# A change to a kernel

A Trainium2 kernel in raw Bass. Each change is traced through the code before it is run; then its result is given, and at the end why.

## The inputs

From the reference program:

~~~python
kernel_name = 'mk_seq_preln_d1_jaxref_r8_476f52'
_drawn_inputs = setup_inputs
def setup_inputs(seed: int=0):
    np.random.seed(seed)
    _w = jnp.asarray
    def _L0_attn_setup():
        import jax, jax.numpy as jnp
        import numpy as np
        D_MODEL = 256
        GN_EPS = 1e-05
        key = jax.random.key(seed)
        ks = jax.random.split(key, 6)
        B, T, D = (4, 256, D_MODEL)
        s = 1.0 / np.sqrt(D)
        return {'x': jax.random.normal(ks[0], (B, T, D), dtype=jnp.float32), 'Wr': jax.random.normal(ks[1], (D, D), dtype=jnp.float32) * s, 'Wk': jax.random.normal(ks[2], (D, D), dtype=jnp.float32) * s, 'Wv': jax.random.normal(ks[3], (D, D), dtype=jnp.float32) * s, 'Wo': jax.random.normal(ks[4], (D, D), dtype=jnp.float32) * s, 'decay': jnp.ones((D,), dtype=jnp.float32) * 0.99, 'gn_weight': jnp.ones((D,), dtype=jnp.float32), 'gn_bias': jnp.zeros((D,), dtype=jnp.float32)}
    _L0_attn_in = _L0_attn_setup()
    def _L0_ffn_setup():
        import jax, jax.numpy as jnp
        import numpy as np
        B, S, D, H = (8, 512, 256, 640)
        def ternarize_weight(w):
            abs_mean = jnp.maximum(jnp.mean(jnp.abs(w)), 1e-05)
            thr = 0.7 * abs_mean
            one = jnp.ones((), dtype=w.dtype)
            q = jnp.where(w > thr, one, jnp.where(w < -thr, -one, jnp.zeros((), dtype=w.dtype)))
            return w + jax.lax.stop_gradient(q * abs_mean - w)
        key = jax.random.key(seed)
        k1, k2, k3 = jax.random.split(key, 3)
        x = jax.random.normal(k1, (B, S, D), dtype=jnp.float32)
        w_fc = jax.random.normal(k2, (H, D), dtype=jnp.float32) / np.sqrt(D).astype(np.float32)
        w_proj = jax.random.normal(k3, (D, H), dtype=jnp.float32) / np.sqrt(H).astype(np.float32)
        return {'x': x, 'w_fc': w_fc, 'w_proj': w_proj}
    _L0_ffn_in = _L0_ffn_setup()
    _d = {'L0_attn_x': _L0_attn_in['x'], 'L0_attn_Wr': _L0_attn_in['Wr'], 'L0_attn_Wk': _L0_attn_in['Wk'], 'L0_attn_Wv': _L0_attn_in['Wv'], 'L0_attn_Wo': _L0_attn_in['Wo'], 'L0_attn_decay': _L0_attn_in['decay'], 'L0_attn_gn_weight': _L0_attn_in['gn_weight'], 'L0_attn_gn_bias': _L0_attn_in['gn_bias'], 'L0_ffn_w_fc': _L0_ffn_in['w_fc'], 'L0_ffn_w_proj': _L0_ffn_in['w_proj']}
    _x0 = _d['L0_attn_x']
    _d['L0_attn_x'] = jax.random.normal(jax.random.fold_in(jax.random.key(seed), 1), (8, 256, 256), dtype=_x0.dtype)
    del _x0
    return _d
def setup_inputs(seed=0):
    import zlib
    import numpy as np
    out = dict(_drawn_inputs(seed))
    spreads = {'L0_attn_decay': (0.9900000095367432, 0.2),
     'L0_attn_gn_weight': (1.0, 0.2),
     'L0_attn_gn_bias': (0.0, 0.1)}
    factors = {}
    for name, (base, spread) in spreads.items():
        noise = np.random.default_rng([zlib.crc32(name.encode()), seed]).standard_normal(out[name].shape)
        drawn = base * np.exp(spread * noise) if base else spread * noise
        out[name] = jnp.asarray(drawn.astype(out[name].dtype))
    for name, factor in factors.items():
        out[name] = (out[name] * factor).astype(out[name].dtype)
    return out
~~~

## The kernel

This version passes the check below. Parts that the changes do not touch are left out, as marked.

~~~python
import numpy as np
import concourse.bass as bass
from concourse import mybir
from contextlib import ExitStack
P = 128
def decay_block_kernel(nc, x, w_qkv, w_out, columns, w_fc, w_proj, out):
    F32, F16, U32 = mybir.dt.float32, mybir.dt.float16, mybir.dt.uint32
    ALU, ACT, AX = mybir.AluOpType, mybir.ActivationFunctionType, mybir.AxisListType
    D = 256
    NB = 8
    T = x.shape[1] // NB // D * P
    CD, CT = D // P, T // P
    N = CT * D
    H = w_fc.shape[1] // CD
    CH = H // P
    assert T == D and N == 512
    EPS = 1e-5
    EXPONENT = 0x7F800000
    X_SCALE = 2.0 ** 8
    Z_MAX = float(np.sqrt(T * D))
    W_SCALE = 2.0 ** 14
    H_SCALE = 2.0 ** -1
    WARM_UP = (9, 1, 4)
    ATTENTION_LOOP = (3, NB - 2)
    FFN_LOOP = (2, NB - 2)
    PAIRS = [(0, 2), (2, 4), (4, CH)]
    ctx = ExitStack()
    with ctx:
        def sb(name, shape, dt):
            return ctx.enter_context(nc.sbuf_tensor(name, shape, dt))
        def sem(name):
            return ctx.enter_context(nc.semaphore(name))
# ... lines 33 to 66 left out
        f_q = sb("f_q", [P, 2, CD * H], F16)
        f_m2 = sb("f_m2", [P, 1], F32)
        f_unscale = sb("f_unscale", [P, 1], F32)
        x_all = sb("x_all", [P, NB * N], F32)
# ... lines 71 to 98 left out
        h_sq = sb("h_sq", [P, CH * T], F32)
        h_hi = [sb(f"h_hi{n}", [P, CH * T], F16) for n in range(2)]
        h_lo = [sb(f"h_lo{n}", [P, CH * T], F16) for n in range(2)]
        ffn_out = sb("ffn_out", [P, N], F32)
        bank = [ctx.enter_context(nc.psum_tensor(f"bank_{n}", [P, 512], F32))
                for n in ("turn", "k", "v", "r", "y", "o", "h0", "h1")]
        b_turn, b_k, b_v, b_r, b_y, b_o = bank[:6]
# ... lines 106 to 110 left out
        in_fc, in_proj, stored = sem("in_fc"), sem("in_proj"), sem("stored")
# ... lines 112 to 121 left out
        ln_step = [sem("ln1_step"), sem("ln2_step")]
        ln_coef_ready = [sem("ln1_coef_ready"), sem("ln2_coef_ready")]
        xn_ready = [sem("xn1_ready"), sem("xn2_ready")]
        turned = [sem("turned1"), sem("turned2")]
        xhi_ready = [sem("xhi1_ready"), sem("xhi2_ready")]
        xlo_ready = [sem("xlo1_ready"), sem("xlo2_ready")]
        k_ready, v_ready, r_ready = sem("k_ready"), sem("v_ready"), sem("r_ready")
        kw_ready, u_ready, scan_ready = sem("kw_ready"), sem("u_ready"), sem("scan_ready")
        gate_ready, o_ready = sem("gate_ready"), sem("o_ready")
        gn_sums_ready = sem("gn_sums_ready")
        gn_spread, gn_step, gn_var_ready, gn_coef_step, gn_coef_ready = sem("gn_spread"), sem("gn_step"), sem("gn_var_ready"), sem("gn_coef_step"), sem("gn_coef_ready")
        z_ready, zhi_ready, zlo_ready = sem("z_ready"), sem("zhi_ready"), sem("zlo_ready")
        y_ready, x2_ready = sem("y_ready"), sem("x2_ready")
        h_ready, relu_ready, hsq_ready, hhi_ready, hlo_ready = sem("h_ready"), sem("relu_ready"), sem("hsq_ready"), sem("hhi_ready"), sem("hlo_ready")
        hlo_last_ready = sem("hlo_last_ready")
        ffn_ready, ffn_sb_ready, out_ready = sem("ffn_ready"), sem("ffn_sb_ready"), sem("out_ready")
        block = ctx.enter_context(nc.Block())
        def need(eng, s, value):
            if not isinstance(value, int) or value > 0:
                eng.wait_ge(s, value)
        def live(b):
            return not isinstance(b, int) or 0 <= b < NB
        def rows(b, tile=0, tiles=CT):
            if isinstance(b, int):
                return x_all[:, b * N + tile * D:b * N + (tile + tiles) * D]
            return x_all[:, bass.ds(b * N + tile * D, tiles * D)]
        def parts(buffer, b, chunk=0, chunks=CD):
            if isinstance(b, int):
                return buffer[:, (b * CD + chunk) * T:(b * CD + chunk + chunks) * T]
            return buffer[:, bass.ds((b * CD + chunk) * T, chunks * T)]
        def part_tile(buffer, b, chunk, tile):
            at = (b * CD + chunk) * T + tile * P
            return buffer[:, at:at + P] if isinstance(b, int) else buffer[:, bass.ds(at, P)]
        def group(b, chunk=0, chunks=CD):
            return parts(o_all, b, chunk, chunks)
        def run_slots(eng, attention_slot, ffn_slot):
            if attention_slot:
                for i in range(ATTENTION_LOOP[0]):
                    attention_slot(i)
                with eng.Fori(*ATTENTION_LOOP) as i:
                    attention_slot(i)
                for i in range(ATTENTION_LOOP[1], NB):
                    attention_slot(i)
            for j in range(FFN_LOOP[0]):
                ffn_slot(j, j % 2)
            with eng.Fori(FFN_LOOP[0] // 2, FFN_LOOP[1] // 2) as pair:
                ffn_slot(2 * pair, 0)
                ffn_slot(2 * pair + 1, 1)
            for j in range(FFN_LOOP[1], NB + 1):
                ffn_slot(j, j % 2)
        @block.sync
        def _(sp):
            sp.dma_start(x_all[:, 0:N], x[:, 0:N]).then_inc(in_x[0], 16)
            for w in range(3):
                sp.dma_start(w_raw[:, w, :], w_qkv[:, w * CD * D:(w + 1) * CD * D]).then_inc(in_wqkv[w], 16)
            sp.dma_start(x_all[:, N:2 * N], x[:, N:2 * N]).then_inc(in_x[1], 16)
            sp.dma_start(w_raw[:, 3, :], w_out).then_inc(in_wout, 16)
            sp.dma_start(x_all[:, 2 * N:3 * N], x[:, 2 * N:3 * N]).then_inc(in_x[2], 16)
            sp.dma_start(f_raw[:, 0, :], w_fc).then_inc(in_fc, 16)
            sp.dma_start(f_raw[:, 1, :], w_proj).then_inc(in_proj, 16)
            sp.dma_start(x_all[:, 3 * N:NB * N], x[:, 3 * N:NB * N]).then_inc(in_x[3], 16)
            def ffn_slot(j, _):
                b = j - 1
                if live(b):
                    need(sp, out_ready, b + 1)
                    where = out[:, b * N:(b + 1) * N] if isinstance(b, int) else out[:, bass.ds(b * N, N)]
                    sp.dma_start(where, rows(b)).then_inc(stored, 16)
            run_slots(sp, None, ffn_slot)
            sp.wait_ge(stored, 16 * NB)
        @block.tensor
        def _(pe):
            def turn(n, b):
                pe.wait_ge(xn_ready[n], CT * (b + 1))
                if n == 1 and isinstance(b, int) and b == 0:
                    pe.wait_ge(xlo_ready[0], NB)
                else:
                    need(pe, xlo_ready[n], b)
                for c in range(CD):
                    for t in range(CT):
                        last = nc.tensor.transpose(b_turn[:, c * T + t * P:c * T + (t + 1) * P],
                                                   xn[n][:, t * D + c * P:t * D + (c + 1) * P], ident[:])
                last.then_inc(turned[n], 1)
            def project(w, b, dst, ready):
                first = isinstance(b, int) and b == 0
                if first:
                    pe.wait_ge(whi_ready, w + 1)
                for e in range(CD):
                    terms = [(wp, xp, c) for wp, xp in ((w_hi, xt_hi[0]), (w_hi, xt_lo[0]), (w_lo, xt_hi[0]))
                             for c in range(CD)]
                    for j, (wp, xp, c) in enumerate(terms):
                        if first and e == 0 and j == 2 * CD:
                            pe.wait_ge(wlo_ready, w + 1)
                        last = nc.tensor.matmul(dst[:, e * T:(e + 1) * T], wp[:, w, c * D + e * P:c * D + (e + 1) * P],
                                                parts(xp, b, c, 1), start=(j == 0), stop=(j == len(terms) - 1))
                last.then_inc(ready, 1)
            def project_k(b):
                pe.wait_ge(xlo_ready[0], b + 1)
                need(pe, kw_ready, b)
                project(0, b, b_k, k_ready)
            def project_v(b):
                need(pe, u_ready, b)
                project(1, b, b_v, v_ready)
            def project_r(b):
                need(pe, gate_ready, b)
                project(2, b, b_r, r_ready)
            def spread_group_stats(b):
                pe.wait_ge(gn_sums_ready, 2 * (b + 1))
                need(pe, gn_step, b)
                nc.tensor.matmul(b_o[:, 0:2], mean_mat[:], gn_sums[:], start=True, stop=True).then_inc(gn_spread, 1)
            def output_product(b):
                pe.wait_ge(zlo_ready, b + 1)
                if y_bank(b) is b_y:
                    need(pe, x2_ready, b)
                for t in range(CT):
                    terms = [(zp, wp, c) for c in range(CD)
                             for zp, wp in ((z_hi, w_hi), (z_hi, w_lo), (z_lo, w_hi))]
                    for j, (zp, wp, c) in enumerate(terms):
                        last = nc.tensor.matmul(y_bank(b)[:, t * D:(t + 1) * D], part_tile(zp, b, c, t),
                                                wp[:, 3, c * D:(c + 1) * D], start=(j == 0), stop=(j == len(terms) - 1))
                last.then_inc(y_ready, 1)
            def hidden_product(b):
                pe.wait_ge(xlo_ready[1], b + 1)
                if isinstance(b, int) and b == 0:
                    pe.wait_ge(fq_ready, CH)
                    pe.wait_ge(kw_ready, NB)
                for p, (h0, h1) in enumerate(PAIRS):
                    need(pe, relu_ready, 3 * b + p - 2)
                    for h in range(h0, h1):
                        terms = [(xp, c) for c in range(CD) for xp in (xt_hi[1], xt_lo[1])]
                        for j, (xp, c) in enumerate(terms):
                            last = nc.tensor.matmul(b_h[p][:, (h - h0) * T:(h - h0 + 1) * T],
                                                    f_q[:, 0, c * H + h * P:c * H + (h + 1) * P], parts(xp, b, c, 1),
                                                    start=(j == 0), stop=(j == len(terms) - 1))
                    last.then_inc(h_ready, 1)
            def last_product(b, n):
                pe.wait_ge(hlo_ready, 2 * (b + 1))
                pe.wait_ge(hlo_last_ready, b + 1)
                need(pe, ffn_sb_ready, b)
                if isinstance(b, int) and b == 0:
                    pe.wait_ge(fq_ready, 2 * CH)
                    pe.wait_ge(gn_step, NB)
                for t in range(CT):
                    terms = [(hp, h) for h in range(CH) for hp in (h_hi[n], h_lo[n])]
                    for j, (hp, h) in enumerate(terms):
                        last = nc.tensor.matmul(b_o[:, t * D:(t + 1) * D], hp[:, h * T + t * P:h * T + (t + 1) * P],
                                                f_q[:, 1, h * D:(h + 1) * D], start=(j == 0), stop=(j == len(terms) - 1))
                last.then_inc(ffn_ready, 1)
            def turn_weight_max(step, first, count):
                pe.wait_ge(wmax_ready, step)
                nc.tensor.transpose(bank[7][0:count, 0:P], w_max[:, first:first + count], ident[:]).then_inc(wmax_turned, 1)
            def spread_weight_max(step, count):
                pe.wait_ge(wdiag_ready, step)
                nc.tensor.matmul(bank[7][:, P:P + count], ones[0:count, :], w_max_diag[0:count, 4 * step - 4:4 * step - 4 + count],
                                 start=True, stop=True).then_inc(wmax_spread, 1)
            def spread_ffn_sums():
                pe.wait_ge(fsum_ready, 2)
                nc.tensor.matmul(bank[6][:, 256:258], ones[:], f_sum[:], start=True, stop=True).then_inc(fsum_spread, 1)
            def attention_slot(i):
                at = i if isinstance(i, int) else None
                if at == 0:
                    project_k(i)
                if live(i + 1):
                    turn(0, i + 1)
                else:
                    turn(1, 0)
                if at != 0:
# ... lines 288 to 300 left out
                if at == 2:
                    pe.wait_ge(wlo_ready, 4)
            def ffn_slot(j, n):
                at = j if isinstance(j, int) else None
                if live(j):
                    hidden_product(j)
                if at == 1:
                    spread_group_stats(NB - 1)
                if live(j + 1):
                    turn(1, j + 1)
                if at == 0:
                    output_product(NB - 3)
                if live(j - 1):
                    last_product(j - 1, 1 - n)
                if at == 1:
                    output_product(NB - 2)
                    output_product(NB - 1)
            def keep_warm(count):
                for _ in range(count):
                    nc.tensor.matmul(bank[6][:, 0:P], ones[:], ones[:], start=True, stop=True)
            pe.wait_ge(consts_ready, 1)
            keep_warm(WARM_UP[0])
            turn_weight_max(1, 0, 3)
# ... lines 324 to 329 left out
        def _(dve):
            steps = [0]
            def step(ins):
                steps[0] += 1
                ins.then_inc(setup_step, 1)
                dve.wait_ge(setup_step, steps[0])
            def layer_stats(n, b, t):
                nc.vector.bn_stats(ln_stats[n][:, t, :], rows(b, t, 1)).then_inc(ln_stats_done[n], 1)
            def await_layer_stats(n, b):
                dve.wait_ge(ln_stats_done[n], CT * (b + 1))
                need(dve, ln_coef_ready[n], b)
            def layer_mean(n, b):
                for t in range(CT):
                    last = nc.vector.bn_aggr(ln_mv[n][:, t, :], ln_stats[n][:, t, :])
                last.then_inc(ln_mv_ready[n], 1)
            def first_stats(b):
                if isinstance(b, int) and b < 4:
                    dve.wait_ge(in_x[b], 16)
                for t in range(CT):
                    layer_stats(0, b, t)
            def low_part(n, b):
                dve.wait_ge(xhi_ready[n], b + 1)
                nc.vector.tensor_tensor(parts(xt_lo[n], b), b_turn[:], parts(xt_hi[n], b),
                                        ALU.subtract).then_inc(xlo_ready[n], 1)
            def weigh_k(b):
                dve.wait_ge(k_ready, b + 1)
                nc.vector.scalar_tensor_tensor(out=kw_sb[:], in0=b_k[:], scalar=unscale[:, 0:1], in1=kv_weight[:],
                                               op0=ALU.mult, op1=ALU.mult).then_inc(kw_ready, 1)
            def kv(b):
                dve.wait_ge(v_ready, b + 1)
                dve.wait_ge(kw_ready, b + 1)
                nc.vector.tensor_tensor(u_sb[:].rearrange("p c t -> p (c t)"), b_v[:], kw_sb[:], ALU.mult).then_inc(u_ready, 1)
            def scan(b, c):
                dve.wait_ge(u_ready, b + 1)
                need(dve, o_ready, b)
                nc.vector.tensor_tensor_scan(state[:, c, :], d_keep[:, c:c + 1].to_broadcast([P, T]),
                                             u_sb[:, c, :], 0.0, ALU.mult, ALU.add).then_inc(scan_ready, 1)
            def group_copy(b):
                dve.wait_ge(gn_spread, b + 1)
                need(dve, gn_coef_ready, b)
                nc.vector.tensor_copy(gn_all[:], b_o[:, 0:2]).then_inc(gn_step, 1)
            def group_variance(b):
                dve.wait_ge(gn_step, b + 1)
                nc.vector.scalar_tensor_tensor(out=gn_nvar[:], in0=gn_all[:, 0:1], scalar=gn_all[:, 0:1],
                                               in1=gn_all[:, 1:2], op0=ALU.mult, op1=ALU.add).then_inc(gn_var_ready, 1)
            def group_eps(b):
                dve.wait_ge(gn_var_ready, 2 * b + 1)
                nc.vector.tensor_scalar(gn_nveps[:], gn_nvar[:], 0.0, EPS, ALU.min,
                                        ALU.subtract).then_inc(gn_var_ready, 1)
            def add_attention(b):
                dve.wait_ge(y_ready, b + 1)
                nc.vector.scalar_tensor_tensor(out=rows(b), in0=y_bank(b)[:], scalar=y_unscale[:], in1=rows(b),
                                               op0=ALU.mult, op1=ALU.add).then_inc(x2_ready, 1)
            def z_low(b):
                dve.wait_ge(zhi_ready, b + 1)
                nc.vector.tensor_tensor(parts(z_lo, b), z_sb[:], parts(z_hi, b), ALU.subtract).then_inc(zlo_ready, 1)
            def square(b, part):
                c0, c2 = ((0, 2), (2, CH))[part]
                dve.wait_ge(relu_ready, 3 * b + (1, 3)[part])
                if part:
                    need(dve, hlo_last_ready, b)
                nc.vector.tensor_tensor(h_sq[:, c0 * T:c2 * T], h_relu[:, c0 * T:c2 * T], h_relu[:, c0 * T:c2 * T],
                                        ALU.mult).then_inc(hsq_ready, 1)
            def square_low(b, part, n):
                c0, c1 = ((0, 2), (2, 4))[part]
                dve.wait_ge(hsq_ready, 2 * b + part + 1)
                dve.wait_ge(hhi_ready, 2 * b + part + 1)
                need(dve, ffn_ready, b - 1)
                nc.vector.tensor_tensor(h_lo[n][:, c0 * T:c1 * T], h_sq[:, c0 * T:c1 * T], h_hi[n][:, c0 * T:c1 * T],
                                        ALU.subtract).then_inc(hlo_ready, 1)
            def weight_max(w, src):
                return nc.vector.tensor_reduce(w_max[:, w:w + 1], src, AX.X, ALU.max, apply_absolute_value=True)
            def gather_weight_max(n, count):
                dve.wait_ge(wmax_turned, n)
                step(nc.vector.tensor_reduce(w_max_all[0:count, n - 1:n], bank[7][0:count, 0:P], AX.X, ALU.max))
                nc.vector.tensor_scalar(w_max_diag[0:count, 4 * n - 4:4 * n - 4 + count], ident[0:count, 0:count],
                                        w_max_all[0:count, n - 1:n], None, ALU.mult).then_inc(wdiag_ready, 1)
            def weight_scale(n, w0, w1):
                dve.wait_ge(wmax_spread, n)
                step(nc.vector.tensor_scalar(w_pow[:, w0:w1], bank[7][:, P:P + w1 - w0], 1e-30, None, ALU.max))
                step(nc.vector.tensor_scalar(w_pow[:, w0:w1].bitcast(U32), w_pow[:, w0:w1].bitcast(U32), EXPONENT, None,
                                             ALU.bitwise_and))
                step(nc.vector.reciprocal(w_inv[:, w0:w1], w_pow[:, w0:w1]))
                nc.vector.tensor_scalar(w_mul[:, w0:w1], w_inv[:, w0:w1], W_SCALE, None, ALU.mult).then_inc(wscale_ready, 1)
                nc.vector.tensor_scalar(unscale[:, w0:w1], w_pow[:, w0:w1], 1.0 / (W_SCALE * X_SCALE), None,
                                        ALU.mult).then_inc(unscale_ready, 1)
            def weight_low(w, src):
                dve.wait_ge(whi_ready, w + 1)
                nc.vector.scalar_tensor_tensor(out=w_lo[:, w, :], in0=src, scalar=w_mul[:, w:w + 1],
                                               in1=w_hi[:, w, :], op0=ALU.mult, op1=ALU.subtract).then_inc(wlo_ready, 1)
            def ternary_scales():
                dve.wait_ge(fsum_spread, 1)
                step(nc.vector.tensor_scalar(f_mean[:], bank[6][:, 256:258], 1.0 / (D * H), 1e-5, ALU.mult, ALU.max))
                step(nc.vector.tensor_scalar(f_thr[:], f_mean[:], 0.7, None, ALU.mult))
                step(nc.vector.tensor_scalar(f_nthr[:], f_thr[:], -1.0, None, ALU.mult))
                step(nc.vector.tensor_tensor(f_m2[:], f_mean[:, 0:1], f_mean[:, 0:1], ALU.mult))
                nc.vector.tensor_scalar(f_unscale[:], f_m2[:], f_mean[:, 1:2], 1.0 / H_SCALE ** 2, ALU.mult,
                                        ALU.mult).then_inc(funscale_ready, 1)
            def columns_of(piece):
                return slice(piece * T, (piece + 1) * T) if isinstance(piece, int) else bass.ds(piece * T, T)
            def below(w, piece):
                nc.vector.tensor_scalar(f_neg[:, w, columns_of(piece)], f_raw[:, w, columns_of(piece)], f_nthr[:, w:w + 1],
                                        None, ALU.is_lt).then_inc(fneg_ready[w], 1)
            def ternary(w, piece):
                where = columns_of(piece)
                dve.wait_ge(fneg_ready[w], piece + 1)
                nc.vector.scalar_tensor_tensor(out=f_q[:, w, where], in0=f_raw[:, w, where], scalar=f_thr[:, w:w + 1],
                                               in1=f_neg[:, w, where], op0=ALU.is_gt, op1=ALU.subtract).then_inc(fq_ready, 1)
            def decay_power(c):
                nc.vector.tensor_tensor_scan(d_power[:, c, 1:], d_keep[:, c:c + 1].to_broadcast([P, T - 1]),
                                             zeros[:, 1:], 1e10, ALU.mult, ALU.add).then_inc(dpower_ready, 1)
            dve.wait_ge(dsig_ready, 1)
            step(nc.vector.tensor_scalar(d_keep[:], d_sig[:], 1e-7, None, ALU.max))
# ... lines 443 to 447 left out
            for w in range(3):
                dve.wait_ge(in_wqkv[w], 16)
                last = weight_max(w, w_raw[:, w, :])
            last.then_inc(wmax_ready, 1)
            gather_weight_max(1, 3)
            dve.wait_ge(ln_mv_ready[0], 1)
# ... lines 454 to 466 left out
            nc.vector.tensor_scalar(kv_weight[:], d_power[:].rearrange("p c t -> p (c t)"), 1.0, unscale[:, 1:2],
                                    ALU.min, ALU.mult).then_inc(kvweight_ready, 1)
            def attention_slot(i):
                at = i if isinstance(i, int) else None
# ... lines 471 to 505 left out
                if at == NB - 1:
                    dve.wait_ge(gate_ready, NB)
                    dve.wait_ge(scan_ready, CD * NB)
                    nc.vector.tensor_tensor(group(at), gate[:], state[:].rearrange("p c t -> p (c t)"),
                                            ALU.mult).then_inc(o_ready, 1)
                if at in (NB - 2, NB - 1):
                    for piece in ((0, 1), (2, 3, 4))[at - (NB - 2)]:
# ... lines 513 to 515 left out
                if at == 0:
# ... lines 517 to 521 left out
                    nc.vector.tensor_scalar(w_max[:, 4:5], gn_w_max[:], Z_MAX, gn_b_max[:], ALU.mult,
                                            ALU.add).then_inc(wmax_ready, 1)
                if at == 1:
                    weight_scale(2, 3, 5)
# ... lines 526 to 529 left out
            def ffn_slot(j, n):
                at = j if isinstance(j, int) else None
                if at == 0:
                    group_copy(NB - 2)
                if at == 1:
                    z_low(NB - 2)
                    add_attention(NB - 3)
                if live(j + 2):
                    dve.wait_ge(x2_ready, NB if at is None else at + 3)
                    layer_stats(1, j + 2, 0)
                    if at == 0:
                        group_variance(NB - 2)
                    layer_stats(1, j + 2, 1)
                    if at == 0:
                        group_eps(NB - 2)
                    await_layer_stats(1, j + 2)
                if live(j):
                    square(j, 0)
                if live(j + 2):
                    layer_mean(1, j + 2)
                if live(j):
                    square_low(j, 0, n)
                if at == 1:
                    z_low(NB - 1)
                if at in (0, 1):
                    low_part(1, j + 1)
                if live(j):
                    square(j, 1)
                if at not in (0, 1) and live(j + 1):
                    low_part(1, j + 1)
                if at == 0:
                    for piece in range(CH):
                        ternary(1, piece)
                    group_copy(NB - 1)
                    group_variance(NB - 1)
                if live(j):
                    square_low(j, 1, n)
                if at == 0:
                    group_eps(NB - 1)
                if at == 1:
                    add_attention(NB - 2)
                    add_attention(NB - 1)
            run_slots(dve, attention_slot, ffn_slot)
        @block.scalar
        def _(act):
            def normalise(n, b):
                act.wait_ge(ln_coef_ready[n], b + 1)
                need(act, turned[n], b)
                for t in range(CT):
                    nc.scalar.activation(xn[n][:, t * D:(t + 1) * D], rows(b, t, 1), ACT.Identity,
                                         bias=ln_bias[n][:, t:t + 1], scale=ln_rs[n][:, t:t + 1]).then_inc(xn_ready[n], 1)
            def high_part(n, b):
                act.wait_ge(turned[n], b + 1)
                nc.scalar.activation(parts(xt_hi[n], b), b_turn[:], ACT.Copy).then_inc(xhi_ready[n], 1)
            def gate_of(b):
                act.wait_ge(r_ready, b + 1)
                need(act, o_ready, b)
                nc.scalar.activation(gate[:], b_r[:], ACT.Sigmoid, scale=unscale[:, 2:3]).then_inc(gate_ready, 1)
            def group_sums(b):
                act.wait_ge(o_ready, b + 1)
                need(act, gn_spread, b)
                for n, function in enumerate((ACT.Copy, ACT.Square)):
                    nc.scalar.activation(gn_copies[n][:], group(b), function,
                                         accum_out=gn_sums[:, n:n + 1]).then_inc(gn_sums_ready, 1)
            def group_normalise(b):
                act.wait_ge(gn_coef_ready, b + 1)
                need(act, zlo_ready, b)
                for c in range(CD):
                    nc.scalar.activation(z_sb[:, c * T:(c + 1) * T], group(b, c, 1), ACT.Identity,
                                         bias=gn_bias[:, c:c + 1], scale=gn_scale[:, c:c + 1]).then_inc(z_ready, 1)
            def z_high(b):
                act.wait_ge(z_ready, CD * (b + 1))
                nc.scalar.activation(parts(z_hi, b), z_sb[:], ACT.Copy).then_inc(zhi_ready, 1)
            def relu(b, p):
                h0, h1 = PAIRS[p]
                act.wait_ge(h_ready, 3 * b + p + 1)
                need(act, hsq_ready, 2 * b)
                nc.scalar.activation(h_relu[:, h0 * T:h1 * T], b_h[p][:, 0:(h1 - h0) * T], ACT.Relu,
                                     scale=H_SCALE / X_SCALE).then_inc(relu_ready, 1)
            def square_high(b, part, n):
                c0, c1 = ((0, 2), (2, CH))[part]
                act.wait_ge(relu_ready, 3 * b + (1, 3)[part])
                need(act, ffn_ready, b - 1)
                nc.scalar.activation(h_hi[n][:, c0 * T:c1 * T], h_relu[:, c0 * T:c1 * T], ACT.Square).then_inc(hhi_ready, 1)
            def copy_ffn(b):
                act.wait_ge(ffn_ready, b + 1)
                need(act, out_ready, b)
                nc.scalar.activation(ffn_out[:], b_o[:], ACT.Copy, scale=f_unscale[:]).then_inc(ffn_sb_ready, 1)
            def weight_high(w, src):
                nc.scalar.activation(w_hi[:, w, :], src, ACT.Copy, scale=w_mul[:, w:w + 1]).then_inc(whi_ready, 1)
            act.dma_start(cols[:], columns).then_inc(in_cols, 16)
            act.wait_ge(in_cols, 16)
            nc.scalar.activation(d_sig[:], decay_c, ACT.Sigmoid).then_inc(dsig_ready, 1)
            normalise(0, 0)
            high_part(0, 0)
            act.wait_ge(wscale_ready, 1)
            for w in range(3):
                weight_high(w, w_raw[:, w, :])
            normalise(0, 1)
            def sum_magnitudes(w):
                act.wait_ge((in_fc, in_proj)[w], 16)
                if w:
                    act.wait_ge(fsum_ready, 1)
                nc.scalar.activation(f_abs[:], f_raw[:, w, :], ACT.Abs, accum_out=f_sum[:, w:w + 1]).then_inc(fsum_ready, 1)
            def attention_slot(i):
# ... lines 635 to 644 left out
                if at == 2:
                    act.wait_ge(wscale_ready, 2)
                    weight_high(3, w_raw[:, 3, :])
                if live(i - 1):
# ... lines 649 to 656 left out
            def ffn_slot(j, n):
                at = j if isinstance(j, int) else None
                if at == 0:
                    z_high(NB - 3)
                if live(j):
                    relu(j, 0)
                    square_high(j, 0, n)
                    relu(j, 1)
                    relu(j, 2)
                if live(j + 1):
                    high_part(1, j + 1)
                if at == 0:
                    group_sums(NB - 1)
                    normalise(1, 2)
                if at == 1:
                    z_high(NB - 1)
                if live(j):
                    square_high(j, 1, n)
                if at != 0 and live(j + 2):
                    normalise(1, j + 2)
                if at == 0:
                    z_high(NB - 2)
                if live(j - 1):
                    if at == 1:
                        act.wait_ge(funscale_ready, 1)
                    copy_ffn(j - 1)
            run_slots(act, attention_slot, ffn_slot)
        @block.gpsimd
        def _(pool):
            def layer_coefficients(n, b):
                need(pool, xn_ready[n], CT * b)
                pool.wait_ge(ln_mv_ready[n], b + 1)
                nc.gpsimd.tensor_tensor(ln_nm[n][:], ln_mv[n][:, :, 0], minus_one[:], ALU.mult).then_inc(ln_step[n], 1)
                nc.gpsimd.tensor_scalar(ln_var[n][:], ln_mv[n][:, :, 1], X_SCALE ** -2, EPS * X_SCALE ** -2,
                                        ALU.mult, ALU.add).then_inc(ln_step[n], 1)
                pool.wait_ge(ln_step[n], 3 * b + 2)
                nc.gpsimd.tensor_tensor(ln_rs[n][:], ln_var[n][:], minus_half[:], ALU.pow).then_inc(ln_step[n], 1)
                pool.wait_ge(ln_step[n], 3 * b + 3)
                nc.gpsimd.tensor_tensor(ln_bias[n][:], ln_nm[n][:], ln_rs[n][:], ALU.mult).then_inc(ln_coef_ready[n], 1)
            def group_coefficients(b):
                need(pool, z_ready, CD * b)
                pool.wait_ge(gn_var_ready, 2 * b + 2)
                nc.gpsimd.tensor_tensor(gn_veps[:], gn_nveps[:], minus_one[:, 0:1], ALU.mult).then_inc(gn_coef_step, 1)
                pool.wait_ge(gn_coef_step, 4 * b + 1)
                nc.gpsimd.tensor_tensor(gn_rs[:], gn_veps[:], minus_half[:, 0:1], ALU.pow).then_inc(gn_coef_step, 1)
                pool.wait_ge(gn_coef_step, 4 * b + 2)
                nc.gpsimd.tensor_tensor(gn_scale[:], gn_wz[:], gn_rs[:].to_broadcast([P, CD]), ALU.mult).then_inc(gn_coef_step, 1)
                pool.wait_ge(gn_coef_step, 4 * b + 3)
                nc.gpsimd.tensor_tensor(gn_shift[:], gn_scale[:], gn_all[:, 0:1].to_broadcast([P, CD]), ALU.mult).then_inc(gn_coef_step, 1)
                pool.wait_ge(gn_coef_step, 4 * b + 4)
                nc.gpsimd.tensor_tensor(gn_bias[:], gn_shift[:], gn_bz[:], ALU.add).then_inc(gn_coef_ready, 1)
            def gate_state(b):
                pool.wait_ge(gate_ready, b + 1)
                pool.wait_ge(scan_ready, CD * (b + 1))
                nc.gpsimd.tensor_tensor(group(b), gate[:], state[:].rearrange("p c t -> p (c t)"), ALU.mult).then_inc(o_ready, 1)
            def group_normalise(b):
                pool.wait_ge(gn_coef_ready, b + 1)
                pool.wait_ge(zlo_ready, b)
                for c in range(CD):
                    nc.gpsimd.tensor_scalar(z_sb[:, c * T:(c + 1) * T], group(b, c, 1), gn_scale[:, c:c + 1],
                                            gn_bias[:, c:c + 1], ALU.mult, ALU.add).then_inc(z_ready, 1)
            def z_low(b):
                pool.wait_ge(zhi_ready, b + 1)
                nc.gpsimd.tensor_tensor(parts(z_lo, b), z_sb[:], parts(z_hi, b), ALU.subtract).then_inc(zlo_ready, 1)
            def last_low(b, n):
                pool.wait_ge(hsq_ready, 2 * b + 2)
                pool.wait_ge(hhi_ready, 2 * b + 2)
                need(pool, ffn_ready, b - 1)
                nc.gpsimd.tensor_tensor(h_lo[n][:, 4 * T:], h_sq[:, 4 * T:], h_hi[n][:, 4 * T:], ALU.subtract).then_inc(hlo_last_ready, 1)
            def add_ffn(b):
                pool.wait_ge(ffn_sb_ready, b + 1)
                nc.gpsimd.tensor_tensor(rows(b), rows(b), ffn_out[:], ALU.add).then_inc(out_ready, 1)
            nc.gpsimd.memset(ident[:], 0.0).then_inc(consts_step, 1)
            pool.wait_ge(consts_step, 1)
            nc.gpsimd.affine_select(out=ident[:], in_=ident[:], compare_op=ALU.not_equal, fill=1.0, base=0,
                                    pattern=[[-1, P]], channel_multiplier=1)
            nc.gpsimd.memset(minus_half[:], -0.5)
            nc.gpsimd.memset(minus_one[:], -1.0)
            nc.gpsimd.memset(ones[:], 1.0)
            nc.gpsimd.memset(mean_mat[:], -1.0 / (P * N))
            nc.gpsimd.memset(zeros[:], 0.0)
            nc.gpsimd.memset(d_power[:, :, 0:1], 1e10).then_inc(consts_ready, 1)
            pool.wait_ge(consts_ready, 1)
            layer_coefficients(0, 0)
            layer_coefficients(0, 1)
            def attention_slot(i):
                at = i if isinstance(i, int) else None
                if live(i - 1):
                    gate_state(i - 1)
                if at == 2:
                    pool.wait_ge(wscale_ready, 2)
                    for wide, narrow in ((gn_wz, gn_w_c), (gn_bz, gn_b_c)):
                        nc.gpsimd.tensor_tensor(wide[:], narrow, w_mul[:, 4:5].to_broadcast([P, CD]),
                                                ALU.mult).then_inc(gnaffine_ready, 1)
                    pool.wait_ge(gnaffine_ready, 2)
                if live(i + 2):
                    layer_coefficients(0, i + 2)
# ... lines 754 to 759 left out
            def ffn_slot(j, n):
                at = j if isinstance(j, int) else None
                if at == 0:
                    group_normalise(NB - 3)
                    z_low(NB - 3)
                if at == 0:
                    group_coefficients(NB - 2)
                    layer_coefficients(1, 2)
                    group_normalise(NB - 2)
                if at == 1:
                    group_coefficients(NB - 1)
                    group_normalise(NB - 1)
                if at != 0 and live(j + 2):
                    layer_coefficients(1, j + 2)
                if live(j):
                    last_low(j, n)
                if live(j - 1):
                    add_ffn(j - 1)
            run_slots(pool, attention_slot, ffn_slot)
def kernel(L0_attn_x, L0_attn_Wr, L0_attn_Wk, L0_attn_Wv, L0_attn_Wo, L0_attn_decay, L0_attn_gn_weight,
           L0_attn_gn_bias, L0_ffn_w_fc, L0_ffn_w_proj):
    import concourse.bacc as bacc
    from concourse.bass_utils import run_bass_kernel_spmd
    def by_partition(a):
        a = np.asarray(a)
        a = a.reshape(a.shape[0] // P, P, -1)
        return np.ascontiguousarray(a.transpose(1, 0, 2).reshape(P, -1))
    B, T, D = L0_attn_x.shape
    arrays = {
        "in_x": by_partition(np.asarray(L0_attn_x).reshape(B * T, D)),
        "in_w_qkv": np.ascontiguousarray(np.concatenate([by_partition(np.asarray(w).T) for w in (L0_attn_Wk, L0_attn_Wv, L0_attn_Wr)], axis=1)),
        "in_w_out": by_partition(np.asarray(L0_attn_Wo).T),
        "in_columns": np.ascontiguousarray(np.concatenate(
            [by_partition(np.asarray(a).reshape(-1, 1)) for a in (L0_attn_decay, L0_attn_gn_weight, L0_attn_gn_bias)], axis=1)),
        "in_w_fc": by_partition(np.asarray(L0_ffn_w_fc).T),
        "in_w_proj": by_partition(np.asarray(L0_ffn_w_proj).T),
    }
    nc = bacc.Bacc("TRN2", target_bir_lowering=False, num_devices=1)
    args = [nc.dram_tensor(n, a.shape, mybir.dt.from_np(a.dtype), kind="ExternalInput").ap() for n, a in arrays.items()]
    result = nc.dram_tensor("result", arrays["in_x"].shape, mybir.dt.float32, kind="ExternalOutput").ap()
    decay_block_kernel(nc, *args, result)
    r = run_bass_kernel_spmd(nc, [arrays], core_ids=[0])
    got = r.results[0]["result"].reshape(P, B * T // P, D)
    return np.ascontiguousarray(got.transpose(1, 0, 2)).reshape(B, T, D)
~~~

## The check

Each version is built for the chip and then run in the instruction-level simulator with its race detector on. The run must end, and the outputs must be finite and agree with the reference within bounds. A version can fail by a data race, a semaphore race, a deadlock, NaN or inf, wrong values, a read of memory that it has not written, or a refusal by the build. The simulator fills memory that was never written with NaN and refuses most reads of bytes that still belong to an earlier tile. The race detector takes semaphore waits and drains, with what follows from them, as order. Queue order serves between TensorE's matmuls and transposes, except in the row-tile case below; on another engine it does not order a compute instruction's write after an earlier compute instruction's read, whatever the distance. It also counts as data races, when nothing orders them, two engines on one PSUM bank and 32-partition quadrant, reads included; two matmuls from different row tiles of one tiling mode into one bank and quadrant; and two Pool instructions in which different Q7 cores both read or both write the same 16 partitions, the cores being counted from each operand's start partition. A wait on an engine's compute instruction covers its earlier compute instructions. Most reads of SBUF or PSUM bytes last written under another tensor's name are refused, padding included.

## Change 1, to the kernel above

~~~diff
--- before.py
+++ after.py
@@ -182,12 +182,17 @@
             sp.dma_start(x_all[:, 3 * N:NB * N], x[:, 3 * N:NB * N]).then_inc(in_x[3], 16)
             def ffn_slot(j, _):
                 b = j - 1
-                if live(b):
-                    need(sp, out_ready, b + 1)
+                if isinstance(j, int) and j == NB:
+                    for t in range(CT):
+                        sp.wait_ge(out_ready, b + t + 1)
+                        where = slice(b * N + t * D, b * N + (t + 1) * D)
+                        sp.dma_start(out[:, where], x_all[:, where]).then_inc(stored, 16)
+                elif live(b):
+                    sp.wait_ge(out_ready, b + 1)
                     where = out[:, b * N:(b + 1) * N] if isinstance(b, int) else out[:, bass.ds(b * N, N)]
                     sp.dma_start(where, rows(b)).then_inc(stored, 16)
             run_slots(sp, None, ffn_slot)
-            sp.wait_ge(stored, 16 * NB)
+            sp.wait_ge(stored, 16 * (NB - 1 + CT))
         @block.tensor
         def _(pe):
             def turn(n, b):
@@ -254,18 +259,28 @@
                                                     start=(j == 0), stop=(j == len(terms) - 1))
                     last.then_inc(h_ready, 1)
             def last_product(b, n):
-                pe.wait_ge(hlo_ready, 2 * (b + 1))
-                pe.wait_ge(hlo_last_ready, b + 1)
+                pe.wait_ge(hlo_ready, 2 * b + 1)
                 need(pe, ffn_sb_ready, b)
                 if isinstance(b, int) and b == 0:
                     pe.wait_ge(fq_ready, 2 * CH)
                     pe.wait_ge(gn_step, NB)
-                for t in range(CT):
-                    terms = [(hp, h) for h in range(CH) for hp in (h_hi[n], h_lo[n])]
-                    for j, (hp, h) in enumerate(terms):
-                        last = nc.tensor.matmul(b_o[:, t * D:(t + 1) * D], hp[:, h * T + t * P:h * T + (t + 1) * P],
-                                                f_q[:, 1, h * D:(h + 1) * D], start=(j == 0), stop=(j == len(terms) - 1))
-                last.then_inc(ffn_ready, 1)
+                apart = isinstance(b, int) and b == NB - 1
+                dst = [b_o[:, 0:D], (b_y if apart else b_o)[:, D:2 * D]]
+                def chunks(t, h0, h1):
+                    for h in range(h0, h1):
+                        for hp in (h_hi[n], h_lo[n]):
+                            last = nc.tensor.matmul(dst[t], hp[:, h * T + t * P:h * T + (t + 1) * P], f_q[:, 1, h * D:(h + 1) * D],
+                                                    start=(h == 0 and hp is h_hi[n]), stop=(h == CH - 1 and hp is h_lo[n]))
+                    return last
+                def await_others():
+                    pe.wait_ge(hlo_ready, 2 * b + 2)
+                    pe.wait_ge(hlo_last_ready, b + 1)
+                chunks(0, 0, 2)
+                if apart:
+                    chunks(1, 0, 2)
+                await_others()
+                chunks(0, 2, CH).then_inc(ffn_ready, 1)
+                chunks(1, 2 if apart else 0, CH).then_inc(ffn_ready, 1)
             def turn_weight_max(step, first, count):
                 pe.wait_ge(wmax_ready, step)
                 nc.tensor.transpose(bank[7][0:count, 0:P], w_max[:, first:first + count], ident[:]).then_inc(wmax_turned, 1)
@@ -394,7 +409,7 @@
                 c0, c1 = ((0, 2), (2, 4))[part]
                 dve.wait_ge(hsq_ready, 2 * b + part + 1)
                 dve.wait_ge(hhi_ready, 2 * b + part + 1)
-                need(dve, ffn_ready, b - 1)
+                need(dve, ffn_ready, CT * (b - 1))
                 nc.vector.tensor_tensor(h_lo[n][:, c0 * T:c1 * T], h_sq[:, c0 * T:c1 * T], h_hi[n][:, c0 * T:c1 * T],
                                         ALU.subtract).then_inc(hlo_ready, 1)
             def weight_max(w, src):
@@ -569,6 +584,11 @@
                 if at == 1:
                     add_attention(NB - 2)
                     add_attention(NB - 1)
+                if at == NB:
+                    for t, got in enumerate((b_o[:, 0:D], b_y[:, D:2 * D])):
+                        dve.wait_ge(ffn_ready, CT * (NB - 1) + t + 1)
+                        nc.vector.scalar_tensor_tensor(out=rows(NB - 1, t, 1), in0=got, scalar=f_unscale[:],
+                                                       in1=rows(NB - 1, t, 1), op0=ALU.mult, op1=ALU.add).then_inc(out_ready, 1)
             run_slots(dve, attention_slot, ffn_slot)
         @block.scalar
         def _(act):
@@ -609,10 +629,10 @@
             def square_high(b, part, n):
                 c0, c1 = ((0, 2), (2, CH))[part]
                 act.wait_ge(relu_ready, 3 * b + (1, 3)[part])
-                need(act, ffn_ready, b - 1)
+                need(act, ffn_ready, CT * (b - 1))
                 nc.scalar.activation(h_hi[n][:, c0 * T:c1 * T], h_relu[:, c0 * T:c1 * T], ACT.Square).then_inc(hhi_ready, 1)
             def copy_ffn(b):
-                act.wait_ge(ffn_ready, b + 1)
+                act.wait_ge(ffn_ready, CT * (b + 1))
                 need(act, out_ready, b)
                 nc.scalar.activation(ffn_out[:], b_o[:], ACT.Copy, scale=f_unscale[:]).then_inc(ffn_sb_ready, 1)
             def weight_high(w, src):
@@ -676,7 +696,7 @@
                     normalise(1, j + 2)
                 if at == 0:
                     z_high(NB - 2)
-                if live(j - 1):
+                if live(j - 1) and at != NB:
                     if at == 1:
                         act.wait_ge(funscale_ready, 1)
                     copy_ffn(j - 1)
@@ -721,7 +741,7 @@
             def last_low(b, n):
                 pool.wait_ge(hsq_ready, 2 * b + 2)
                 pool.wait_ge(hhi_ready, 2 * b + 2)
-                need(pool, ffn_ready, b - 1)
+                need(pool, ffn_ready, CT * (b - 1))
                 nc.gpsimd.tensor_tensor(h_lo[n][:, 4 * T:], h_sq[:, 4 * T:], h_hi[n][:, 4 * T:], ALU.subtract).then_inc(hlo_last_ready, 1)
             def add_ffn(b):
                 pool.wait_ge(ffn_sb_ready, b + 1)
@@ -773,7 +793,7 @@
                     layer_coefficients(1, j + 2)
                 if live(j):
                     last_low(j, n)
-                if live(j - 1):
+                if live(j - 1) and at != NB:
                     add_ffn(j - 1)
             run_slots(pool, attention_slot, ffn_slot)
 def kernel(L0_attn_x, L0_attn_Wr, L0_attn_Wk, L0_attn_Wv, L0_attn_Wo, L0_attn_decay, L0_attn_gn_weight,
~~~

### Trace

1. The diff, in order:
   - SP: block 7 is stored as two halves of `x_all`, waiting for `out_ready` at 8 and 9. Blocks 0 to 6 are stored as before. The final `stored` count becomes 16 * 9.
   - PE `last_product`: waits `hlo_ready` at 2b+1, runs part of tile 0, then takes the other waits. `ffn_ready` gains two increments a block. For b = 7, tile 1 goes to `b_y[:, 256:512]`.
   - DVE `square_low`: the `ffn_ready` threshold is scaled by CT.
   - DVE slot NB: two new instructions read `b_o` and `b_y`, update `rows(7)` and increment `out_ready`.
   - ACT `square_high` and `copy_ffn`: thresholds scaled. `copy_ffn(7)` is removed.
   - Pool `last_low`: threshold scaled. `add_ffn(7)` is removed.

2. SP's byte count. T = D = 256, CT = 2, N = 512. Blocks 0 to 6 give seven stores and block 7 gives two, so `stored` ends at 16 * 9 = 144 = 16 * (8 - 1 + 2). The slices are 3584:3840 and 3840:4096, which tile block 7 exactly. `if ... elif` gives j = 0 no store (b = -1). The count agrees.

3. Early start in `last_product`. Does `chunks(0, 0, 2)` read unfinished operands? It reads columns 0 to 2T of `h_hi[n]` and `h_lo[n]`. `square_low(b, 0, n)` writes `h_lo` there after `dve.wait_ge(hhi_ready, 2 * b + part + 1)`, and its increment is number 2b+1 on `hlo_ready`, whose increments all come from DVE. For b = 0 the wait is 1; for b = 3 it is 7; for b = 7 it is 15. ACT's `square_high(b, 0)` stands before that value through `hhi_ready`, so both operands are ready. For h = 2 to 4, `await_others` takes `hlo_ready` 2b+2 (`h_hi` part 1 through the DVE wait on `hhi_ready` 2b+2) and `hlo_last_ready` b+1 for Pool's h = 4. Those waits close it.

4. Accumulation. For b < 7, both halves are in `b_o`; tile 0 runs h = 0 to 4 to its stop before tile 1 starts, so tile 1's start flag clears bits of a finished group only. For b = 7, tiles 0 and 1 are both open at once: `chunks(0,0,2)`, `chunks(1,0,2)`, then the rest. The Trainium skill's PSUM page says that a start clears the whole 2 KiB bank on the written quadrants, which would destroy an open group in the same bank. Here `dst[1]` is in `b_y`, another bank, so neither start touches the other group.

5. Is `b_y` free for b = 7? Its known reader is `add_attention` on DVE, the last of which stands in slot 1. PE's `hlo_ready` 15 comes from `square_low(7, 0)` in DVE slot 7, after that read. The definitions of `y_bank` and `b_h` are left out; `hidden_product` uses `b_h`, and its ACT readers for block 7 (`relu`) precede the `hhi_ready` and `hsq_ready` values that lead to `hlo_ready` 15 and 16. `b_o` for b = 7 waits `ffn_sb_ready` 7, so `copy_ffn(6)` has finished reading.

6. `ffn_ready` consumers. `need(dve, ffn_ready, CT * (b - 1))` at b = 2 is 2, both increments of block 0, and at b = 7 it is 12, block 5 complete: the last user of the same `h_lo[n]`. `square_high` and `last_low` match. `copy_ffn(b)` waits 2(b+1), which is 2 at b = 0 and 14 at b = 6. PE alone increments, in order, so the thresholds are consistent. The printed lines show no unscaled consumer.

7. New DVE instructions. Each has one PSUM input, one SBUF input and a `[P, 1]` float32 scalar, with a float32 SBUF output: legal. At t = 0 the wait is 15, after tile 0's last matmul; PE may still write `b_y`, while DVE reads only `b_o`. At t = 1 the wait is 16. `f_unscale` was written early on DVE, and the PE value 15 follows `hlo_ready` 15, which covers it. `rows(7)` was last written by `add_attention(7)` and read by `normalise(1, 7)`; `turn(1, 7)` on PE waits `xn_ready` for that, well before `ffn_ready` 15. The data side of these instructions closes.

8. `out_ready` now has two producers: Pool's `add_ffn(b)` for b = 0 to 6, seven increments, and DVE's two. SP's waits are 1 to 7 for blocks 0 to 6, then 8 and 9. Can DVE's first increment come while Pool's seventh is outstanding? DVE waits `ffn_ready` 15, so the chain goes through PE's `last_product(7)`. Its waits are `hlo_ready` 15 and 16, `ffn_sb_ready` 7 and `hlo_last_ready` 8.

9. Each of those against `add_ffn(6)`:
   - `ffn_sb_ready` 7 is ACT's `copy_ffn(6)`, which itself waits `need(act, out_ready, 6)`: that covers `add_ffn(5)`, not `add_ffn(6)`. The same value releases both PE's `last_product(7)` and Pool's `add_ffn(6)`, so these run side by side.
   - `hlo_last_ready` 8 is `last_low(7, 1)`. In Pool slot 7 the code has `last_low(j, n)` first and `add_ffn(j - 1)` after it, so this wait does not cover `add_ffn(6)`.
   - `hlo_ready` 15 and 16 come from DVE slot 7, which waits on nothing from `add_ffn(6)`.
   
   DVE slot NB itself adds only the `ffn_ready` wait. The removed `copy_ffn(7)` carried `need(act, out_ready, 7)`, and the removed `add_ffn(7)` sat behind `add_ffn(6)` on one queue; both former ties are gone.

10. Consequence with numbers. After Pool's six increments `out_ready` is 6. SP stands at `sp.wait_ge(out_ready, b + 1)` with b = 6, so it wants 7. Pool's `add_ffn(6)` gives 7, but DVE's t = 0 instruction may give 7 as well, and then SP stores `rows(6)` while Pool is writing it. Likewise 8 can be DVE's second increment without Pool's seventh. No increment order makes the wait of 7 mean one event. The matmuls of block 7 give Pool some time in practice, but time is not an order, and a detector that judges by waits sees the two increments unordered.

11. Earlier `out_ready` waits are safe: `copy_ffn(6)`'s value 6 precedes DVE's increments, since those need `ffn_sb_ready` 7. Deadlock is not suggested: every awaited total is reached (`out_ready` 9, `ffn_ready` 16, `stored` 144). Values would be right if Pool finishes first.

12. Weighing: operands, banks, accumulation and counts close. The fault is `out_ready` shared by Pool and DVE without an order between `add_ffn(6)` and the DVE update of block 7. It is structural, present on every schedule as an unordered pair of increments meeting SP's wait of 7; the data race on `rows(6)` in `x_all` follows from it and depends on that wait passing early. The forecast is a semaphore race.

Verdict before the run: it fails with a semaphore race (chance of passing: 8 in 100).

### Result

The version failed with a semaphore race.

~~~text
SemaphoreRace: DVE (I-1541) increments semaphore 177:out_ready from 7 to 8 and is not ordered after SP (I-96)'s wait for it >= 7, which can be met by Pool (I-2299) (incremented it to 7) and also by this update: on hardware the wait may pass after either.
~~~

## Trying a fix

Steps 8 to 10 found it. I-2299 is Pool's `add_ffn(6)`, I-96 SP's `out_ready` wait of 7, and I-1541 a DVE update in slot `NB`. DVE must wait for Pool's seven increments before its first; a wait there keeps the split stores.

~~~diff
--- before.py
+++ after.py
@@ -586,4 +586,5 @@
                     add_attention(NB - 1)
                 if at == NB:
+                    dve.wait_ge(out_ready, NB - 1)
                     for t, got in enumerate((b_o[:, 0:D], b_y[:, D:2 * D])):
                         dve.wait_ge(ffn_ready, CT * (NB - 1) + t + 1)
~~~

DVE's increments now follow the seven that SP's wait of 7 counts, so they are safe even if SP passes later; 8 and 9 come from DVE in order. `add_ffn(6)` needs nothing from DVE slot `NB`, so no cycle arises. The remaining risk is a hidden fault in the early tile 1 writes: the left-out `b_h` likely omits `b_y`, but `hlo_ready` 15 would not cover `relu(7, 1)` and `relu(7, 2)` otherwise. Chance of passing: 90 in 100.

The patched version passed the check.

The run confirms that no fault is reported once DVE's first update follows Pool's seven increments, though the patched version was not run on a chip. It cures the fault and keeps the split stores, but gives up overlap of `add_ffn(6)` with DVE's block 7 update. "DVE must wait" is too strong: a semaphore for DVE's increments alone would also serve. The forecast guessed at the left-out `b_h`.

## Why change 1 failed

An increment that a wait did not count is safe when it is ordered after that wait or after the increments that the wait counted; this one is ordered after neither. The rule follows from the check's message and from how a wait for at least a count works. Before the change Pool alone incremented `out_ready`, on one queue, so each value meant one block.

A chip could be harmed by the code's own order: if DVE comes first, SP can store `rows(6)` before `add_ffn(6)` has finished. That order was not run.

The trace in hindsight. Step 9 decided it, and it holds: neither `last_low(7, 1)` nor `copy_ffn(6)` brings `add_ffn(6)` into PE's chain. Step 10 then names SP's wait. Recounted: `stored` 144, `ffn_ready` 16, `out_ready` 9 and DVE's waits 15 and 16, all right. Step 5 rested partly on the left-out `y_bank` and `b_h`, and its sentence on `relu` is too wide: of block 7's three, `hlo_ready` 15 covers `relu(7, 0)` only, and 16 covers the other two. The patched version leaves `last_product` and the reads of `b_o` and `b_y` as they were and passes, so those doubts close for the check. The data race on `rows(6)` that steps 10 and 12 add has no ground there, since DVE can no longer supply the count for SP's wait before Pool does.

To carry over. When a change lets a second engine increment an existing semaphore, check that for every earlier threshold on it the new increments are ordered after the wait or after the increments that it counts, tracing each wait to the exact instruction on its queue.
